# A change to a kernel

A Trainium2 kernel in raw Bass. Each change is traced through the code before it is run; then its result is given, and at the end why.

## The inputs

The reference program's inputs, by name, type and shape:

~~~text
x: float32 [8, 256, 512]
ctx_2048: float32 [8, 256, 512]
mask_BxS2_ff1: float32 [8, 256]
L0_xattn_Wq: float32 [512, 512]
L0_xattn_bq: float32 [512]
L0_xattn_Wk: float32 [512, 512]
L0_xattn_bk: float32 [512]
L0_xattn_Wv: float32 [512, 512]
L0_xattn_bv: float32 [512]
L0_xattn_Wqf: float32 [64, 32]
L0_xattn_Wkf: float32 [64, 32]
L0_xattn_Wo: float32 [512, 512]
L0_xattn_bo: float32 [512]
L0_ffn_w_gate: float32 [2048, 512]
L0_ffn_w_up: float32 [2048, 512]
L0_ffn_w_down: float32 [512, 2048]
L0_ffn_subln_weight: float32 [2048]
~~~

## The kernel

This version passes the check below. Parts that the changes do not touch are left out, as marked.

~~~python
from contextlib import ExitStack
import concourse.bass as bass
from concourse import mybir
F32 = mybir.dt.float32
F16 = mybir.dt.float16
BF16 = mybir.dt.bfloat16
I16 = mybir.dt.int16
I8 = mybir.dt.int8
ALU = mybir.AluOpType
ACT = mybir.ActivationFunctionType
AX_X = mybir.AxisListType.X
RADD = bass.bass_isa.ReduceOp.add
P = 128
B, S, H = 8, 256, 512
NH, HD, FD, FF = 16, 32, 64, 2048
T = B * S
NT = T // P
GT = 4
G = NT // GT
GN = GT * P
BPG = GN // S
TPB = S // P
KC = H // P
PAIRS = NH // 2
FK = FF // P
NC = 3 * KC
ROUND = 1.5 * 2.0 ** 23
CW = FF // 2
NCH = NC * FF // CW
CPM = NCH // 3
KVW = 2 * HD + 2
W_SCALE = 16.0
F_SCALE = 4.0
KV_DOWN = 2.0 ** -8
DEN_SCALE = W_SCALE * F_SCALE * 4.0
LN_EPS, SUB_EPS, CLIP_EPS, DEN_EPS = 1e-5, 1e-6, 1e-5, 1e-8
ORDER = (
# ... lines 38 to 44 left out
CHUNK_AFTER_ACT = [("F", 7), ("Q", 0), ("K", 0), ("K", 2), ("V", 0), ("T", 0), ("T", 1), ("T", 3)]
CHUNK_AFTER_DVE = [("Q", 0), ("Q", 2), ("K", 1), ("K", 3), ("N", 3), ("V", 2), ("T", 2), ("O", 2)]
WEIGH_AFTER = [("F", 7), ("Q", 0), ("Q", 1), ("Q", 2), ("K", 1), ("K", 2), ("K", 3), ("V", 0),
               ("T", 0), ("T", 1), ("T", 2), ("T", 3)]
STAGES = {
# ... lines 50 to 60 left out
PER = {s: sum(1 for o in ORDER if o[0] == s) for s in STAGES}
def bank(stage, i):
    return ORDER.index((stage, i)) % 8
def first_bank(stage, i):
    return "KV".index(stage) * KC + i
def before_in_bank(stage, i, first, last):
    at = ORDER.index((stage, i))
    for j in range(at - 1, -1, -1):
        if j % 8 == at % 8 and not (last and ORDER[j][0] in "KV"):
            return ORDER[j][0], 0, ORDER[j][1]
    if first:
        return "KV"[at % 8 // KC], 1, at % 8 % KC
    j = [j for j in range(len(ORDER)) if j % 8 == at % 8][-1]
    return ORDER[j][0], 1, ORDER[j][1]
class Chain:
    def __init__(self, eng, sem):
        self.eng, self.sem, self.base, self.turn, self.per, self.n = eng, sem, 0, None, 0, 0
    def start(self, turn=None, per=0, turns=1):
        self.turn, self.per, self.n, self.turns = turn, per, 0, turns
    def end(self):
        assert self.turn is None or self.n == self.per, (self.n, self.per)
        self.base += self.n * self.turns
    def __call__(self, instruction):
        self.n += 1
        instruction.then_inc(self.sem, 1)
        at = self.base + self.n
        if self.turn is not None:
            at = self.turn * self.per + at
        self.eng.wait_ge(self.sem, at)
def layer_kernel(nc, x, ctxT, maskT, wqT, wkT, wvT, woT, wqfT, wkfT, bqT, bkT, bv, bo, wffn, sublnw, out):
    with ExitStack() as top:
        def keep(name, shape, dt=F32):
            return top.enter_context(nc.sbuf_tensor(name, shape, dt))
        ps = top.enter_context(nc.psum_tensor("ps", [P, 8, 512], F32))
        xs = keep("xs", [P, NT, H])
# ... lines 96 to 99 left out
        identh = keep("identh", [P, P], BF16)
        wmean = keep("wmean", [P, 3])
        ln2 = SecondLN(keep, lambda name: top.enter_context(nc.semaphore(name)), xs, xq, xmax)
# ... lines 103 to 105 left out
def attention(nc, ps, xs, tern, ln2, ident, identh, wmean, x, ctxT, maskT, wqT, wkT, wvT, woT, wqfT, wkfT,
              bqT, bkT, bv, bo, wffn):
    with ExitStack() as ctx:
        def sb(name, shape, dt=F32):
            return ctx.enter_context(nc.sbuf_tensor(name, shape, dt))
        def sem(name):
            return ctx.enter_context(nc.semaphore(name))
# ... lines 113 to 187 left out
        @block.sync
        def _(sp):
            for c in range(KC):
                sp.dma_start(wf["k"][:, c], w_dram["k"][:, c]).then_inc(wk_in[c], 16)
            sp.dma_start(bqk[:, 0, :], bkT).then_inc(small_in, 16)
            sp.dma_start(bqk[:, 1, :], bqT).then_inc(small_in, 16)
            sp.dma_start(masks[:, :], maskT).then_inc(small_in, 16)
            bv_heads = bv.rearrange("(a s e) -> s a e", s=2, e=HD)
            for s in range(2):
                sp.dma_start(bvb[64 * s:64 * s + 64], bv_heads[s:s + 1].broadcast_to((64, PAIRS, HD)))\
                    .then_inc(small_in, 16)
            sp.dma_start(wf["v"], w_dram["v"]).then_inc(w_in["v"], 16)
            sp.wait_ge(feat_zero, 1)
            for i in range(4):
                for w, a in ((0, wkfT), (1, wqfT)):
                    sp.dma_start(featf[HD * i:HD * i + HD, w, FD * i:FD * i + FD], a).then_inc(feat_in, 16)
            sp.dma_start(xs[:, 0:GT, :], x_dram[0]).then_inc(x_in, 16)
            sp.dma_start(wf["q"], w_dram["q"]).then_inc(w_in["q"], 16)
            sp.dma_start(wf["o"], w_dram["o"]).then_inc(w_in["o"], 16)
            sp.wait_ge(x_in, 16)
            sp.dma_start(xs[:, GT:2 * GT, :], x_dram[1]).then_inc(x_in, 16)
            sp.wait_ge(w_low, 2)
            for c in range(NCH):
                if c >= 2:
                    sp.wait_ge(chunk_used, c - 1)
                sp.dma_start(wst[:, c % 2], wffn[c]).then_inc(chunk_in[c % 2], 16)
            def chunks(g, o):
                for j in range(CPM):
                    c = g * CPM + ((o - 1) * CPM + j)
                    sp.wait_ge(chunk_used, c + (NCH - 1))
                    sp.dma_start(wst[:, j % 2], wffn[bass.ds(c, 1)].rearrange("o p n -> (o p) n"))\
                        .then_inc(chunk_in[j % 2], 16)
            with sp.Fori(0, G - 2) as g:
                sp.wait_ge(x_in, g * 16 + 32)
                sp.dma_start(xs[:, bass.ds(g * GT + 2 * GT, GT), :],
                             x_dram[bass.ds(g + 2, 1)].rearrange("o p t h -> (o p) t h")).then_inc(x_in, 16)
                chunks(g, 1)
            chunks(0, G - 1)
        @block.gpsimd
        def _(pool):
            link = Chain(pool, pool_chain)
            link.start()
            nc.gpsimd.memset(featf, 0.0).then_inc(feat_zero, 1)
            nc.gpsimd.memset(magic[:, 0:1], ROUND).then_inc(ident_ok, 1)
            nc.gpsimd.memset(magic[:, 1:2], 1.0 - ROUND).then_inc(ident_ok, 1)
            pool.dma_start(bob[:, :], bo.rearrange("(a n) -> a n", a=1).broadcast_to((P, H))).then_inc(bo_in, 16)
            nc.gpsimd.memset(zero[:, :], 0.0)
            link(nc.gpsimd.memset(ident[:, :], 0.0))
            link(nc.gpsimd.affine_select(out=ident[:, :], in_=ident[:, :], compare_op=ALU.not_equal, fill=1.0,
                                         base=0, pattern=[[-1, P]], channel_multiplier=1))
            nc.gpsimd.tensor_copy(identh[:, :], ident[:, :]).then_inc(ident_ok, 1)
            nc.gpsimd.memset(kvf[:, :, :, :], 0.0).then_inc(ident_ok, 1)
            link.end()
            def mask_columns(g, o):
                for m, v in ((maskh, vh), (maskl, vl)):
                    nc.gpsimd.tensor_copy(v[:, :, :, 2 * HD], m[:, bass.ds(g * GT + o * GT, GT)].unsqueeze(2)
                                          .broadcast_to((P, GT, PAIRS))).then_inc(mask_cols, 1)
            def turn(g, o, last):
                if not last:
                    pool.wait_ge(ctx_in, g * 16 + (o * 16 + 16))
                    pool.wait_ge(filled["V"], g * GT + (o * GT + GT))
                    nc.gpsimd.tensor_tensor(ctxh[:, 0, :], ctxf[:, 0, :], zero[:, :].broadcast_to((P, GN)), ALU.add)\
                        .then_inc(ctx_high, 1)
                    for c in range(1, KC):
                        nc.gpsimd.tensor_scalar(ctxh[:, c, :], ctxf[:, c, :], 1.0, 0.0, ALU.mult, ALU.add)\
                            .then_inc(ctx_high, 1)
                    for c in range(KC):
                        pool.wait_ge(ctx_high, g * KC + ((o + 1) * KC + c + 1))
                        nc.gpsimd.tensor_tensor(ctxl[:, c, :], ctxf[:, c, :], ctxh[:, c, :], ALU.subtract)\
                            .then_inc(ctx_split, 1)
                pool.wait_ge(bo_in, 16)
                for t in range(GT):
                    pool.wait_ge(xn_ok, g * GT + (o * GT + t + 1))
                    xt = xs[:, bass.ds(g * GT + (o * GT + t), 1), :]
                    nc.gpsimd.tensor_tensor(xt, xt, bob[:, :].unsqueeze(1), ALU.add).then_inc(xb_ok, 1)
                if not last:
                    pool.wait_ge(filled["S"], g * 2 * BPG + (o + 1) * 2 * BPG)
                    mask_columns(g, o + 1)
            def load_ctx(g, source):
                pool.wait_ge(ctx_split, g)
                pool.dma_start(ctxf[:, :, :], source).then_inc(ctx_in, 16)
            load_ctx(KC, ctx_dram[1])
            pool.wait_ge(bias_ok, 4)
            mask_columns(0, 0)
            turn(0, 0, False)
            load_ctx(2 * KC, ctx_dram[2])
            pool.wait_ge(chunk_used, NCH)
            nc.gpsimd.partition_all_reduce(wtot[:, :], wsum[:, :], P, RADD).then_inc(tot_ok, 1)
            with pool.Fori(0, G - 3) as g:
                turn(g, 1, False)
                load_ctx(g * KC + 3 * KC, ctx_dram[bass.ds(g + 3, 1)].rearrange("o p c n -> (o p) c n"))
            turn(0, G - 2, False)
            turn(0, G - 1, True)
        @block.scalar
        def _(act):
            for c in range(KC):
                act.dma_start(ctxf[:, c], ctx_dram[0][:, c]).then_inc(ctx0_in[c], 16)
            for c in range(KC):
                act.wait_ge(wk_in[c], 16)
                nc.scalar.activation(wh["k"][:, c], wf["k"][:, c], ACT.Copy, scale=W_SCALE).then_inc(wk_high, 1)
                act.wait_ge(ctx0_in[c], 16)
                nc.scalar.activation(ctxh[:, c], ctxf[:, c], ACT.Copy).then_inc(ctx_high, 1)
            def weight(n):
                act.wait_ge(w_in[n], 16)
                nc.scalar.activation(wh[n][:, :, :], wf[n], ACT.Copy, scale=W_SCALE).then_inc(w_high, 1)
            def hi(stage, count, out, in_, func, **kw):
                act.wait_ge(filled[stage], count)
                nc.scalar.activation(out, in_, func, **kw).then_inc(high[stage], 1)
            def hi_k(m, count, b):
                hi("K", count, qkTh[:, m, :], ps[:, b, :], ACT.Identity, bias=bqk[:, 0, m:m + 1])
            def hi_v(t, count, b, col):
                hi("V", count, vh[:, t, :, 0:2 * HD], ps[:, b, :].rearrange("p (a e) -> p a e", a=PAIRS),
                   ACT.Copy, scale=masks[:, bass.ds(col, 1)])
            def root(var, ready, to, done, count):
                act.wait_ge(ready, count)
                nc.scalar.activation(to[:, :], var[:, :], ACT.Sqrt).then_inc(done, 1)
            def normalise(g, o, tiles):
                act.wait_ge(rstd_ok, g + (o + 1))
                for t in tiles:
                    nc.scalar.activation(xn[:, t % 2:t % 2 + 1, :], xs[:, bass.ds(g * GT + (o * GT + t), 1), :],
                                         ACT.Identity, bias=shift[:, t:t + 1], scale=rstd[:, t:t + 1])\
                        .then_inc(xn_ok, 1)
            weight("v")
            act.wait_ge(feat_in, 8 * 16)
            nc.scalar.activation(feath[:, :, :], featf, ACT.Copy, scale=F_SCALE).then_inc(feat_high, 1)
            root(lnv, ln_var, sd, ln_sd, 1)
            act.wait_ge(bias_ok, 4)
# ... lines 315 to 322 left out
            def turn(g, o, first, last):
                def n(per, count=0):
                    return g * per + (o * per + count)
                def weigh(chunks):
                    for c in chunks:
                        act.wait_ge(chunk_in[c % 2], 16 * (c // 2 + 1))
                        nc.scalar.activation(wst[:, c % 2], wst[:, c % 2], ACT.Abs,
                                             accum_out=wsum[:, c:c + 1]).then_inc(chunk_used, 1)
                def chunk(j):
                    if j == 0:
                        act.wait_ge(winv_ok, n(1))
                    act.wait_ge(chunk_in[j % 2], n(CPM // 2 * 16, 16 * (NCH // 2 - CPM // 2 + j // 2 + 1)))
                    nc.scalar.activation(wst[:, j % 2], wst[:, j % 2], ACT.Identity, bias=magic[:, 0:1],
                                         scale=winv_g[:, :]).then_inc(rounded, 1)
                    act.wait_ge(rounded, n(CPM, j + 1 - CPM))
                    nc.scalar.activation(wst[:, j % 2], wst[:, j % 2], ACT.Relu, bias=magic[:, 1:2])\
                        .then_inc(above, 1)
# ... lines 340 to 343 left out
                for stage, i in ORDER:
# ... lines 345 to 358 left out
                    elif stage == "R":
# ... lines 360 to 362 left out
                        if i == PAIRS - 1:
                            act.wait_ge(drained["S"], n(2 * BPG, 2 * BPG))
                            nc.scalar.activation(kvh[:, :], kvf[:, :], ACT.Copy).then_inc(kv_high, 1)
                    elif stage == "K":
                        if i == 0:
# ... lines 368 to 394 left out
        def _(dve):
# ... lines 396 to 403 left out
            def weight(n, count):
                dve.wait_ge(w_high, count)
                nc.vector.scalar_tensor_tensor(out=wl[n][:, :, :], in0=wf[n], scalar=W_SCALE,
                                               in1=wh[n][:, :, :], op0=ALU.mult, op1=ALU.subtract)\
                    .then_inc(w_low, 1)
            def low(stage, count, out, in0, in1, scalar, op0):
                dve.wait_ge(high[stage], count)
                nc.vector.scalar_tensor_tensor(out=out, in0=in0, scalar=scalar, in1=in1, op0=op0,
                                               op1=ALU.subtract).then_inc(drained[stage], 1)
            def low_k(m, count, b):
                low("K", count, qkTl[:, m, :], ps[:, b, :], qkTh[:, m, :], bqk[:, 0, m:m + 1], ALU.add)
            def low_v(t, count, b, col):
                low("V", count, vl[:, t, :, 0:2 * HD], ps[:, b, :].rearrange("p (a e) -> p a e", a=PAIRS),
                    vh[:, t, :, 0:2 * HD], masks[:, bass.ds(col, 1)], ALU.mult)
            def first_stats(g, o):
                dve.wait_ge(x_in, g * 16 + (o * 16 + 16))
                for t in range(GT):
                    nc.vector.bn_stats(st[:, t, :], xs[:, bass.ds(g * GT + (o * GT + t), 1), :])
                mean_and_variance(nc, dve, link, st, mv, lnv, ln_var)
            def first_ln(g, o):
                dve.wait_ge(ln_sd, g + (o + 1))
                newton(nc, link, sd, lnv, nt0, rstd)
                nc.vector.scalar_tensor_tensor(out=shift[:, :], in0=mv[:, :, 0], scalar=-1.0, in1=rstd[:, :],
                                               op0=ALU.mult, op1=ALU.mult).then_inc(rstd_ok, 1)
# ... lines 428 to 450 left out
            def turn(g, o, first, last):
                def n(per, count=0):
                    return g * per + (o * per + count)
                def chunk(j):
                    dve.wait_ge(above, n(CPM, j + 1 - CPM))
                    nc.vector.tensor_scalar(ternh[:, bass.ds(n(CPM, j - CPM), 1), :], wst[:, j % 2].unsqueeze(1),
                                            2.0, 1.0, ALU.min, ALU.subtract).then_inc(chunk_used, 1)
                def tile(t):
                    return xs[:, bass.ds(n(GT, t), 1), :]
                if not first:
                    nc.vector.tensor_copy(winv_g[:, :], winv[:, bass.ds(n(1, -1), 1)]).then_inc(winv_ok, 1)
                for stage, i in ORDER:
                    if stage == "X":
# ... lines 464 to 581 left out
        def _(pe):
            def products(acc, pairs, first=True, last=True):
                for n, (a, b) in enumerate(pairs):
                    mm = nc.tensor.matmul(acc, a, b, start=first and n == 0, stop=last and n == len(pairs) - 1)
                return mm
            def split(a, b):
                return [(a[0], b[0]), (a[0], b[1]), (a[1], b[0])]
            def channels_first(n, src, c, m):
                return split([w[:, c, m * P:(m + 1) * P] for w in (wh[n], wl[n])], [s[:, c, :] for s in src])
            def tokens_first(n, src, c, t):
                return split([s[:, c, t * P:(t + 1) * P] for s in src], [w[:, c, :] for w in (wh[n], wl[n])])
            def unit(g, stage, i, first, last):
# ... lines 594 to 610 left out
                elif stage in "XT":
# ... lines 612 to 614 left out
                    else:
                        pe.wait_ge(drained["N"], g * 2 * GT + 2 * i + 2)
                    src = xn if stage == "X" else o_tiles
                    for c in range(KC):
                        mm = nc.tensor.transpose(ps_bank[:, c * P:(c + 1) * P], src[:, i % 2, c * P:(c + 1) * P],
                                                 ident[:, :])
                elif stage == "F":
# ... lines 622 to 624 left out
                    for k in range(2):
                        mm = products(ps_bank[:, 256 * k:256 * k + 256], split(
                            [a[:, 2 * j + k, t * P:(t + 1) * P] for a in (qkTh, qkTl)],
                            [f[:, 0, :] for f in (feath, featl)]))
                elif stage == "R":
                    pe.wait_ge(drained["Q"], g * KC + i // 2 + 1)
                    k = i % 2
                    mm = products(ps_bank, split([f[:, 1, k * P:(k + 1) * P] for f in (feath, featl)],
                                                 [a[:, i // 2, :] for a in (qkTh, qkTl)]))
                elif stage == "S":
# ... lines 635 to 638 left out
                    for k in range(4):
                        a = 4 * j + k
                        mm = products(ps_bank[:, KVW * k:KVW * k + 2 * HD + 1], [
                            x for t in range(TPB * b, TPB * b + TPB)
                            for x in split([f[:, t, a * P:(a + 1) * P] for f in kf],
                                           [v[:, t, a, 0:2 * HD + 1] for v in (vh, vl)])])
                elif stage == "N":
# ... lines 646 to 648 left out
                    for k in range(4):
                        a = 4 * j + k
                        mm = products(ps_bank[:, KVW * k:KVW * k + KVW], split(
                            [f[:, a, t * P:(t + 1) * P] for f in qf], [m[:, t // TPB, a, :] for m in (kvh, kvl)]))
                mm.then_inc(filled[stage], 1)
            for c in range(KC):
                pe.wait_ge(wk_low, c + 1)
                pe.wait_ge(ctx_split, c + 1)
                for m in range(KC):
                    mm = products(ps[:, first_bank("K", m), :], channels_first("k", (ctxh, ctxl), c, m),
                                  c == 0, c == KC - 1)
                    if c == KC - 1:
                        mm.then_inc(filled["K"], 1)
            pe.wait_ge(w_low, 1)
            for t in range(GT):
# ... lines 664 to 673 left out
def mean_and_variance(nc, dve, link, stats, means, var, ready):
    dve.drain()
    for t in range(GT):
        i = nc.vector.bn_aggr(means[:, t, :], stats[:, t, :])
    link(i)
    nc.vector.tensor_scalar(var[:, :], means[:, :, 1], LN_EPS, None, ALU.add).then_inc(ready, 1)
class SecondLN:
    def __init__(self, keep, sem, xs, xq, xmax):
        self.xs, self.xq, self.xmax = xs, xq, xmax
        self.stats = keep("ln2_stats", [P, GT, 6])
        self.means = keep("ln2_means", [P, GT, 2])
        self.var, self.sd = keep("ln2_var", [P, GT]), keep("ln2_sd", [P, GT])
        self.t, self.rstd = keep("ln2_t", [P, GT]), keep("ln2_rstd", [P, GT])
        self.ends = keep("ln2_ends", [P, 2, GT])
        self.qscale = keep("ln2_qscale", [P, GT])
        self.var_ok, self.sd_ok = sem("ln2_var_ok"), sem("ln2_sd_ok")
    def statistics(self, nc, dve, g, o, t):
        dve.drain()
        tile = self.xs[:, bass.ds(g * GT + (o * GT + t), 1), :]
        nc.vector.bn_stats(self.stats[:, t, :], tile)
        nc.vector.tensor_reduce(self.ends[:, 0, t:t + 1], tile, AX_X, ALU.max)
        nc.vector.tensor_reduce(self.ends[:, 1, t:t + 1], tile, AX_X, ALU.min)
    def largest(self, nc, dve, link):
        ends, mean = self.ends, self.means[:, :, 0]
        mean_and_variance(nc, dve, link, self.stats, self.means, self.var, self.var_ok)
        nc.vector.tensor_tensor(ends[:, 0, :], ends[:, 0, :], mean, ALU.subtract)
        link(nc.vector.tensor_tensor(ends[:, 1, :], mean, ends[:, 1, :], ALU.subtract))
        link(nc.vector.tensor_tensor(ends[:, 0, :], ends[:, 0, :], ends[:, 1, :], ALU.max))
    def scale(self, nc, dve, link, g, o):
# ... lines 703 to 705 left out
        link(nc.vector.tensor_tensor(ends[:, 0, :], ends[:, 0, :], self.rstd[:, :], ALU.mult))
        nc.vector.tensor_scalar(self.xmax[:, bass.ds(g * GT + o * GT, GT)], ends[:, 0, :], CLIP_EPS, None, ALU.max)
        link(nc.vector.tensor_scalar(ends[:, 1, :], ends[:, 0, :], CLIP_EPS, None, ALU.max))
        link(nc.vector.reciprocal(q[:, :], ends[:, 1, :]))
        link(nc.vector.scalar_tensor_tensor(out=q[:, :], in0=q[:, :], scalar=127.0, in1=self.rstd[:, :],
                                            op0=ALU.mult, op1=ALU.mult))
    def quantise(self, nc, link, g, o, tiles):
        for t in tiles:
            at = bass.ds(g * GT + (o * GT + t), 1)
            i = nc.vector.tensor_scalar(self.xq[:, at, :], self.xs[:, at, :], self.means[:, t, 0:1],
                                        self.qscale[:, t:t + 1], ALU.subtract, ALU.mult)
        link(i)
def newton(nc, link, sd, var, t, rstd):
    link(nc.vector.reciprocal(rstd[:, :], sd[:, :]))
    link(nc.vector.tensor_tensor(t[:, :], rstd[:, :], rstd[:, :], ALU.mult))
    link(nc.vector.tensor_tensor(t[:, :], t[:, :], var[:, :], ALU.mult))
    link(nc.vector.tensor_scalar(t[:, :], t[:, :], -0.5, 1.5, ALU.mult, ALU.add))
    link(nc.vector.tensor_tensor(rstd[:, :], rstd[:, :], t[:, :], ALU.mult))
def ffn(nc, ps, xs, tern, xq, xmax, ln2, identh, wmean, sublnw, out):
    with ExitStack() as ctx:
        def sb(name, shape, dt=F32):
            return ctx.enter_context(nc.sbuf_tensor(name, shape, dt))
        def sem(name):
            return ctx.enter_context(nc.semaphore(name))
        NB = FF // 512
        subln = sb("subln", [P, FF])
        xqb = sb("xqb", [P, 2, H], BF16)
        xqT = sb("xqT", [P, 2, KC, P], BF16)
        relu = sb("relu", [P, 2, 512])
        relu2 = sb("relu2", [P, 2, 512])
        acts = sb("acts", [P, 2, FF])
        actg = sb("actg", [P, 2, FF])
        square = sb("square", [P, 2, FF // 2], BF16)
        aq = sb("aq", [P, 2, FF], I16)
        aqT = sb("aqT", [P, 2, FK, P], BF16)
        res = sb("res", [P, 2, H])
        cube = sb("cube", [P, NT])
        cube2 = sb("cube2", [P, NT])
        down_scale = sb("down_scale", [P, 1])
        k3 = sb("k3", [P, 1])
        ssq = sb("ssq", [P, 2, 2])
        amax = sb("amax", [P, 2, 2])
        mean2, var, sd = sb("mean2", [P, 1]), sb("var", [P, 1]), sb("sdf", [P, 1])
        nt, rstd, cr = sb("nt", [P, 1]), sb("rstdf", [P, 1]), sb("cr", [P, 1])
        mx, my, inv, qs = sb("mx", [P, 1]), sb("my", [P, 1]), sb("inv", [P, 1]), sb("qs", [P, 1])
        dq = sb("dq", [P, 2])
        subln_in = sem("subln_in")
        xqb_ok, L_filled, xqT_ok = sem("xqb_ok"), sem("L_filled"), sem("xqT_ok")
        G_filled, U_filled, relu_ok, relu2_ok = sem("G_filled"), sem("U_filled"), sem("relu_ok"), sem("relu2_ok")
        acts_ok, actg_ok, ssq_ok = sem("acts_ok"), sem("actg_ok"), sem("ssq_ok")
        var_ok, sd_ok, aq_ok = sem("var_ok"), sem("sd_ok"), sem("aq_ok")
        T_filled, aqT_ok, D_filled, res_ok = sem("T_filled"), sem("aqT_ok"), sem("D_filled"), sem("res_ok")
        out_done = [sem(f"out_done_{k}") for k in range(2)]
        chain = sem("ffn_chain")
        gate_w = [tern[:, c, :] for c in range(KC)]
        up_w = [tern[:, KC + c, :] for c in range(KC)]
        down_w = tern[:, 2 * KC:3 * KC, :].rearrange("p c (k n) -> p (c k) n", n=H)
        lbank = ps[:, 4, 0:H // 2].bitcast(BF16).rearrange("p (c n) -> p c n", c=KC)
        tbank = [ps[:, 5 + h, :].bitcast(BF16).rearrange("p (k n) -> p k n", n=P) for h in range(2)]
        tbank_i = [ps[:, 5 + h, :].bitcast(I16).rearrange("p (k n) -> p k n", n=P) for h in range(2)]
        out_dram = out.rearrange("(t p) h -> t p h", p=P)
        PEEL = 4
        def steps(eng, step, link=None, links=0):
            if link:
                link.start()
            for s0 in range(PEEL):
                step(0, s0)
            turns = (NT - PEEL) // 2 - 1
            if link:
                link.end()
            with eng.Fori(0, turns) as i:
                if link:
                    link.start(i, 2 * links, turns)
                step(i, PEEL)
                step(i, PEEL + 1)
                if link:
                    link.end()
            if link:
                link.start()
            for s0 in range(NT - 2, NT + 2):
                step(0, s0)
            if link:
                link.end()
        def counter(i, s0):
            def n(per, count=0):
                return i * (2 * per) + (s0 * per + count)
            return n
        block = ctx.enter_context(nc.Block())
        @block.sync
        def _(sp):
            sp.dma_start(subln[:, :], sublnw.rearrange("(a n) -> a n", a=1).broadcast_to((P, FF)))\
                .then_inc(subln_in, 16)
            def step(i, s0):
                if s0 < 2:
                    return
                n = counter(i, s0)
                sp.wait_ge(res_ok, n(1, -1))
                sp.dma_start(out_dram[bass.ds(n(1, -2), 1)].rearrange("o p h -> (o p) h"), res[:, s0 % 2, :])\
                    .then_inc(out_done[s0 % 2], 16)
            steps(sp, step)
            for k in range(2):
                sp.wait_ge(out_done[k], 16 * NT // 2)
        @block.gpsimd
        def _(pool):
            def to_bf16(i, s0):
                n = counter(i, s0)
                if s0 > 0:
                    pool.wait_ge(L_filled, n(1))
                nc.gpsimd.tensor_copy(xqb[:, (s0 + 1) % 2, :].unsqueeze(1), xq[:, bass.ds(n(1, 1), 1), :])\
                    .then_inc(xqb_ok, 1)
            nc.gpsimd.tensor_scalar(xqb[:, 0, :], xq[:, 0, :], 1.0, 0.0, ALU.mult, ALU.add).then_inc(xqb_ok, 1)
            pool.wait_ge(subln_in, 16)
            def step(i, s0):
                n = counter(i, s0)
                if s0 < NT - 1:
                    to_bf16(i, s0)
                if s0 >= NT:
                    return
                if s0 > 1:
                    pool.wait_ge(aq_ok, n(1, -1))
                for c in range(NB):
                    q = slice(512 * c, 512 * c + 512)
                    pool.wait_ge(acts_ok, n(NB, c + 1))
                    nc.gpsimd.tensor_tensor(actg[:, s0 % 2, q], acts[:, s0 % 2, q], subln[:, q], ALU.mult)\
                        .then_inc(actg_ok, 1)
            steps(pool, step)
        @block.scalar
        def _(act):
            def x_turned(i, s0):
                n = counter(i, s0)
                if s0 > 0:
                    act.wait_ge(U_filled, n(NB))
                act.wait_ge(L_filled, n(1, 2))
                nc.scalar.activation(xqT[:, (s0 + 1) % 2], lbank, ACT.Copy).then_inc(xqT_ok, 1)
            x_turned(0, -1)
            def step(i, s0):
                n = counter(i, s0)
                def quarter(c):
                    act.wait_ge(G_filled, n(NB, c + 1))
                    if s0 > 0 or c >= 2:
                        act.wait_ge(relu2_ok, n(NB, c - 1))
                    nc.scalar.activation(relu[:, c % 2, :], ps[:, 2 * (c % 2), :], ACT.Relu).then_inc(relu_ok, 1)
                    act.wait_ge(relu_ok, n(NB, c + 1))
                    if s0 > 0 or c >= 2:
                        act.wait_ge(acts_ok, n(NB, c - 1))
                    nc.scalar.activation(relu2[:, c % 2, :], relu[:, c % 2, :], ACT.Square).then_inc(relu2_ok, 1)
                def squares(h):
                    act.wait_ge(acts_ok, n(NB, 2 * h + 2))
                    if s0 > 0:
                        act.wait_ge(ssq_ok, n(2, h - 1))
                    nc.scalar.activation(square[:, h], acts[:, s0 % 2, FF // 2 * h:FF // 2 * h + FF // 2],
                                         ACT.Square, accum_out=ssq[:, s0 % 2, h:h + 1]).then_inc(ssq_ok, 1)
                if s0 < NT:
                    quarter(0)
                    quarter(1)
                    quarter(2)
                    if s0 < NT - 1:
                        x_turned(i, s0)
                    squares(0)
                    quarter(3)
                if s0 < NT:
                    squares(1)
                if 0 < s0 <= NT:
                    if s0 >= 3:
                        act.wait_ge(D_filled, n(1, -2))
                    for h in range(2):
                        act.wait_ge(T_filled, n(2, h - 1))
                        nc.scalar.activation(aqT[:, (s0 - 1) % 2, 8 * h:8 * h + 8, :], tbank_i[h], ACT.Copy)\
                            .then_inc(aqT_ok, 1)
                if s0 < NT:
                    act.wait_ge(var_ok, n(1, 1))
                    nc.scalar.activation(sd[:, :], var[:, :], ACT.Sqrt).then_inc(sd_ok, 1)
                if s0 == 0:
                    act.wait_ge(ln2.var_ok, G)
                    nc.scalar.activation(ln2.sd[:, :], ln2.var[:, :], ACT.Sqrt).then_inc(ln2.sd_ok, 1)
            steps(act, step)
        @block.vector
        def _(dve):
            link = Chain(dve, chain)
            def cubes(c):
                link(nc.vector.tensor_tensor(cube[:, c], xmax[:, c], xmax[:, c], ALU.mult))
                link(nc.vector.tensor_tensor(cube[:, c], cube[:, c], xmax[:, c], ALU.mult))
                link(nc.vector.tensor_scalar(cube[:, c], cube[:, c], k3[:, 0:1], None, ALU.mult))
                link(nc.vector.tensor_tensor(cube2[:, c], cube[:, c], cube[:, c], ALU.mult))
                link(nc.vector.tensor_scalar(cube2[:, c], cube2[:, c], 1.0 / FF, None, ALU.mult))
            link.start()
            link(nc.vector.tensor_tensor(k3[:, :], wmean[:, 0:1], wmean[:, 0:1], ALU.mult))
            link(nc.vector.tensor_scalar(k3[:, :], k3[:, :], wmean[:, 1:2], 127.0 ** -3, ALU.mult, ALU.mult))
            nc.vector.tensor_scalar(down_scale[:, :], wmean[:, 2:3], 1.0 / 127.0, None, ALU.mult)
            cubes(slice(0, NT - GT))
            ln2.statistics(nc, dve, 0, G - 1, 2)
            ln2.statistics(nc, dve, 0, G - 1, 3)
            link.end()
            def step(i, s0):
                n = counter(i, s0)
                k = s0 % 2
                def multiply(c):
                    dve.wait_ge(relu2_ok, n(NB, c + 1))
                    dve.wait_ge(U_filled, n(NB, c + 1))
                    nc.vector.tensor_tensor(acts[:, k, 512 * c:512 * c + 512], relu2[:, c % 2, :],
                                            ps[:, 2 * (c % 2) + 1, :], ALU.mult).then_inc(acts_ok, 1)
                def largest(h):
                    dve.wait_ge(actg_ok, n(NB, 2 * h + 2))
                    return nc.vector.tensor_reduce(amax[:, k, h:h + 1],
                                                   actg[:, k, FF // 2 * h:FF // 2 * h + FF // 2], AX_X,
                                                   ALU.max, apply_absolute_value=True)
                if s0 < NT:
                    multiply(0)
                if 0 < s0 <= NT:
                    if s0 > 2:
                        dve.wait_ge(T_filled, n(2, -4))
                    nc.vector.tensor_scalar(aq[:, 1 - k, :], actg[:, 1 - k, :], qs[:, 0:1], None, ALU.mult)\
                        .then_inc(aq_ok, 1)
                if s0 < NT:
                    multiply(1)
                if s0 > 1:
                    dve.wait_ge(D_filled, n(1, -1))
                    if s0 >= NT:
                        dve.wait_ge(aq_ok, NT)
                    if s0 > 3:
                        dve.wait_ge(out_done[k], i * 16 + 16 * (s0 // 2 - 1))
                    nc.vector.scalar_tensor_tensor(out=res[:, k:k + 1, :], in0=ps[:, 7, :].unsqueeze(1),
                                                   scalar=dq[:, k:k + 1], in1=xs[:, bass.ds(n(1, -2), 1), :],
                                                   op0=ALU.mult, op1=ALU.add).then_inc(res_ok, 1)
                if s0 >= NT:
                    return
                if s0 == 0:
                    ln2.largest(nc, dve, link)
                if s0 == 1:
                    ln2.scale(nc, dve, link, 0, G - 1)
                if s0 == 2:
                    ln2.quantise(nc, link, 0, G - 1, range(GT))
# ... lines 938 to 942 left out
                dve.wait_ge(ssq_ok, n(2, 2))
                col = bass.ds(n(1), 1)
                link(nc.vector.tensor_scalar(mean2[:, :], ssq[:, k, 0:1], ssq[:, k, 1:2], None, ALU.add))
                nc.vector.tensor_scalar(var[:, :], mean2[:, :], cube2[:, col], SUB_EPS, ALU.mult, ALU.add)\
                    .then_inc(var_ok, 1)
                link(largest(1))
                nc.vector.tensor_tensor(mx[:, :], amax[:, k, 0:1], amax[:, k, 1:2], ALU.max)
                dve.wait_ge(sd_ok, n(1, 1))
                link(nc.vector.reciprocal(rstd[:, :], sd[:, :]))
                link(nc.vector.scalar_tensor_tensor(out=nt[:, :], in0=rstd[:, :], scalar=rstd[:, 0:1],
                                                    in1=var[:, :], op0=ALU.mult, op1=ALU.mult))
                link(nc.vector.tensor_scalar(nt[:, :], nt[:, :], -0.5, 1.5, ALU.mult, ALU.add))
                link(nc.vector.scalar_tensor_tensor(out=cr[:, :], in0=nt[:, :], scalar=rstd[:, 0:1],
                                                    in1=cube[:, col], op0=ALU.mult, op1=ALU.mult))
                link(nc.vector.tensor_scalar(my[:, :], mx[:, :], cr[:, 0:1], CLIP_EPS, ALU.mult, ALU.max))
                nc.vector.tensor_tensor(dq[:, k:k + 1], my[:, :], down_scale[:, :], ALU.mult)
                link(nc.vector.reciprocal(inv[:, :], my[:, :]))
                link(nc.vector.tensor_scalar(qs[:, :], inv[:, :], 127.0, cr[:, 0:1], ALU.mult, ALU.mult))
            steps(dve, step, link, 9)
        @block.tensor
        def _(pe):
            def turn_x(i, s0):
                n = counter(i, s0)
                if s0 >= 0:
                    pe.wait_ge(xqT_ok, n(1, 1))
                pe.wait_ge(xqb_ok, n(1, 2))
                for c in range(KC):
                    mm = nc.tensor.transpose(lbank[:, c, :], xqb[:, (s0 + 1) % 2, c * P:(c + 1) * P], identh[:, :])
                mm.then_inc(L_filled, 1)
            turn_x(0, -1)
            def step(i, s0):
                n = counter(i, s0)
                def gate_up(c):
                    pe.wait_ge(xqT_ok, n(1, 1))
                    for weights, b, free, fill in ((gate_w, 0, relu_ok, G_filled), (up_w, 1, acts_ok, U_filled)):
                        if s0 > 0 or c >= 2:
                            pe.wait_ge(free, n(NB, c - 1))
                        for k in range(KC):
                            mm = nc.tensor.matmul(ps[:, 2 * (c % 2) + b, :], xqT[:, s0 % 2, k, :],
                                                  weights[k][:, 512 * c:512 * c + 512], start=(k == 0),
                                                  stop=(k == KC - 1))
                        mm.then_inc(fill, 1)
                if s0 < NT:
                    gate_up(0)
                    gate_up(1)
                if s0 > 1:
                    if s0 > 2:
                        pe.wait_ge(res_ok, n(1, -2))
                    for k in range(FK):
                        pe.wait_ge(aqT_ok, n(2, k // 8 - 3))
                        mm = nc.tensor.matmul(ps[:, 7, :], aqT[:, s0 % 2, k, :], down_w[:, k, :],
                                              start=(k == 0), stop=(k == FK - 1))
                    mm.then_inc(D_filled, 1)
                if s0 < NT:
                    gate_up(2)
                if s0 < NT - 1:
                    turn_x(i, s0)
                if 0 < s0 <= NT:
                    pe.wait_ge(aq_ok, n(1))
                    if s0 > 1:
                        pe.wait_ge(aqT_ok, n(2, -2))
                    for h in range(2):
                        for k in range(8):
                            mm = nc.tensor.transpose(
                                tbank[h][:, k, :],
                                aq[:, (s0 - 1) % 2, (8 * h + k) * P:(8 * h + k + 1) * P].bitcast(BF16),
                                identh[:, :])
                        mm.then_inc(T_filled, 1)
                if s0 < NT:
                    gate_up(3)
            steps(pe, step)
def kernel(**inputs):
    import numpy as np
    import concourse.bacc as bacc
    from concourse.bass_utils import run_bass_kernel_spmd
    a = {k.removeprefix("L0_xattn_").removeprefix("L0_ffn_"): np.asarray(v) for k, v in inputs.items()}
    def cols(v):
        return np.ascontiguousarray(v.reshape(-1, P).T)
    def blocks(w):
        return w.reshape(KC, P, FF // CW, CW).transpose(0, 2, 1, 3).reshape(CPM, P, CW)
    down = a["w_down"].T.reshape(KC, FK // KC, P, H).transpose(0, 2, 1, 3).reshape(KC * P, FF)
    arrays = {
        "x": a["x"].reshape(T, H),
        "ctxT": a["ctx_2048"].reshape(T, H).T,
        "maskT": cols(a["mask_BxS2_ff1"].reshape(T)),
        "wqT": a["Wq"].T, "wkT": a["Wk"].T, "wvT": a["Wv"].T, "woT": a["Wo"].T,
        "wqfT": a["Wqf"].T, "wkfT": a["Wkf"].T,
        "bqT": cols(a["bq"]), "bkT": cols(a["bk"]), "bv": a["bv"], "bo": a["bo"],
        "wffn": np.concatenate([blocks(a["w_gate"].T), blocks(a["w_up"].T), blocks(down)]),
        "sublnw": a["subln_weight"],
    }
    arrays = {k: np.ascontiguousarray(v) for k, v in arrays.items()}
    nc = bacc.Bacc("TRN2", target_bir_lowering=False, num_devices=1)
    aps = {k: nc.dram_tensor(f"in_{k}", v.shape, F32, kind="ExternalInput").ap() for k, v in arrays.items()}
    out = nc.dram_tensor("out", (T, H), F32, kind="ExternalOutput").ap()
    layer_kernel(nc, out=out, **aps)
    r = run_bass_kernel_spmd(nc, [{f"in_{k}": v for k, v in arrays.items()}], core_ids=[0])
    return r.results[0]["out"].reshape(B, S, H)
~~~

## The check

Each version is built for the chip and then run in the instruction-level simulator with its race detector on. The run must end, and the outputs must be finite and agree with the reference within bounds. A version can fail by a data race, a semaphore race, a deadlock, NaN or inf, wrong values, a read of memory that it has not written, or a refusal by the build. The simulator fills memory that was never written with NaN and refuses most reads of bytes that still belong to an earlier tile.

## Change 1, to the kernel above

~~~diff
--- before.py
+++ after.py
@@ -737,6 +737,7 @@
         actg = sb("actg", [P, 2, FF])
         square = sb("square", [P, 2, FF // 2], BF16)
         aq = sb("aq", [P, 2, FF], I16)
+        aqTi = sb("aqTi", [P, 2, FK, P], I16)
         aqT = sb("aqT", [P, 2, FK, P], BF16)
         res = sb("res", [P, 2, H])
         cube = sb("cube", [P, NT])
@@ -748,23 +749,23 @@
         mean2, var, sd = sb("mean2", [P, 1]), sb("var", [P, 1]), sb("sdf", [P, 1])
         nt, rstd, cr = sb("nt", [P, 1]), sb("rstdf", [P, 1]), sb("cr", [P, 1])
         mx, my, inv, qs = sb("mx", [P, 1]), sb("my", [P, 1]), sb("inv", [P, 1]), sb("qs", [P, 1])
-        dq = sb("dq", [P, 2])
+        dq = sb("dq", [P, NT])
         subln_in = sem("subln_in")
-        xqb_ok, L_filled, xqT_ok = sem("xqb_ok"), sem("L_filled"), sem("xqT_ok")
+        xqb_ok, x0_filled, x0_ok = sem("xqb_ok"), sem("x0_filled"), sem("x0_ok")
+        xqT_in = [sem(f"xqT_in_{k}") for k in range(2)]
+        aqTi_in = [sem(f"aqTi_in_{k}") for k in range(2)]
         G_filled, U_filled, relu_ok, relu2_ok = sem("G_filled"), sem("U_filled"), sem("relu_ok"), sem("relu2_ok")
         acts_ok, actg_ok, ssq_ok = sem("acts_ok"), sem("actg_ok"), sem("ssq_ok")
         var_ok, sd_ok, aq_ok = sem("var_ok"), sem("sd_ok"), sem("aq_ok")
-        T_filled, aqT_ok, D_filled, res_ok = sem("T_filled"), sem("aqT_ok"), sem("D_filled"), sem("res_ok")
+        aqT_ok, D_filled, res_ok = sem("aqT_ok"), sem("D_filled"), sem("res_ok")
         out_done = [sem(f"out_done_{k}") for k in range(2)]
         chain = sem("ffn_chain")
         gate_w = [tern[:, c, :] for c in range(KC)]
         up_w = [tern[:, KC + c, :] for c in range(KC)]
         down_w = tern[:, 2 * KC:3 * KC, :].rearrange("p c (k n) -> p (c k) n", n=H)
-        lbank = ps[:, 4, 0:H // 2].bitcast(BF16).rearrange("p (c n) -> p c n", c=KC)
-        tbank = [ps[:, 5 + h, :].bitcast(BF16).rearrange("p (k n) -> p k n", n=P) for h in range(2)]
-        tbank_i = [ps[:, 5 + h, :].bitcast(I16).rearrange("p (k n) -> p k n", n=P) for h in range(2)]
+        x0_bank = ps[:, 7, 0:H // 2].bitcast(BF16).rearrange("p (c n) -> p c n", c=KC)
         out_dram = out.rearrange("(t p) h -> t p h", p=P)
-        PEEL = 4
+        PEEL = 6
         def steps(eng, step, link=None, links=0):
             if link:
                 link.start()
@@ -782,7 +783,7 @@
                     link.end()
             if link:
                 link.start()
-            for s0 in range(NT - 2, NT + 2):
+            for s0 in range(NT - 2, NT + 3):
                 step(0, s0)
             if link:
                 link.end()
@@ -790,18 +791,21 @@
             def n(per, count=0):
                 return i * (2 * per) + (s0 * per + count)
             return n
+        def turned(i, t0):
+            return i * 16 + 16 * (t0 // 2 + 1)
+        def x_turned(i, t0):
+            return i * 16 + 16 * ((t0 + 1) // 2)
         block = ctx.enter_context(nc.Block())
         @block.sync
         def _(sp):
             sp.dma_start(subln[:, :], sublnw.rearrange("(a n) -> a n", a=1).broadcast_to((P, FF)))\
                 .then_inc(subln_in, 16)
             def step(i, s0):
-                if s0 < 2:
-                    return
                 n = counter(i, s0)
-                sp.wait_ge(res_ok, n(1, -1))
-                sp.dma_start(out_dram[bass.ds(n(1, -2), 1)].rearrange("o p h -> (o p) h"), res[:, s0 % 2, :])\
-                    .then_inc(out_done[s0 % 2], 16)
+                if s0 > 2:
+                    sp.wait_ge(res_ok, n(1, -2))
+                    sp.dma_start(out_dram[bass.ds(n(1, -3), 1)].rearrange("o p h -> (o p) h"),
+                                 res[:, (s0 - 3) % 2, :]).then_inc(out_done[(s0 - 3) % 2], 16)
             steps(sp, step)
             for k in range(2):
                 sp.wait_ge(out_done[k], 16 * NT // 2)
@@ -809,8 +813,10 @@
         def _(pool):
             def to_bf16(i, s0):
                 n = counter(i, s0)
-                if s0 > 0:
-                    pool.wait_ge(L_filled, n(1))
+                if s0 == 1:
+                    pool.wait_ge(x0_filled, 1)
+                if s0 > 1:
+                    pool.wait_ge(xqT_in[(s0 - 1) % 2], x_turned(i, s0 - 1))
                 nc.gpsimd.tensor_copy(xqb[:, (s0 + 1) % 2, :].unsqueeze(1), xq[:, bass.ds(n(1, 1), 1), :])\
                     .then_inc(xqb_ok, 1)
             nc.gpsimd.tensor_scalar(xqb[:, 0, :], xq[:, 0, :], 1.0, 0.0, ALU.mult, ALU.add).then_inc(xqb_ok, 1)
@@ -831,20 +837,15 @@
             steps(pool, step)
         @block.scalar
         def _(act):
-            def x_turned(i, s0):
-                n = counter(i, s0)
-                if s0 > 0:
-                    act.wait_ge(U_filled, n(NB))
-                act.wait_ge(L_filled, n(1, 2))
-                nc.scalar.activation(xqT[:, (s0 + 1) % 2], lbank, ACT.Copy).then_inc(xqT_ok, 1)
-            x_turned(0, -1)
+            act.wait_ge(x0_filled, 1)
+            nc.scalar.activation(xqT[:, 0], x0_bank, ACT.Copy).then_inc(x0_ok, 1)
             def step(i, s0):
                 n = counter(i, s0)
                 def quarter(c):
                     act.wait_ge(G_filled, n(NB, c + 1))
                     if s0 > 0 or c >= 2:
                         act.wait_ge(relu2_ok, n(NB, c - 1))
-                    nc.scalar.activation(relu[:, c % 2, :], ps[:, 2 * (c % 2), :], ACT.Relu).then_inc(relu_ok, 1)
+                    nc.scalar.activation(relu[:, c % 2, :], ps[:, c % 2, :], ACT.Relu).then_inc(relu_ok, 1)
                     act.wait_ge(relu_ok, n(NB, c + 1))
                     if s0 > 0 or c >= 2:
                         act.wait_ge(acts_ok, n(NB, c - 1))
@@ -858,21 +859,31 @@
                 if s0 < NT:
                     quarter(0)
                     quarter(1)
+                if s0 < NT - 1 and s0 > 0:
+                    act.wait_ge(U_filled, n(NB))
+                if s0 < NT - 1:
+                    act.wait_ge(xqb_ok, n(1, 2))
+                if s0 < NT:
+                    squares(0)
+                if s0 < NT - 1:
+                    act.dma_start_transpose(xqT[:, (s0 + 1) % 2], xqb[:, (s0 + 1) % 2, :])\
+                        .then_inc(xqT_in[(s0 + 1) % 2], 16)
+                if 0 < s0 <= NT:
+                    act.wait_ge(aq_ok, n(1))
+                if 2 < s0 <= NT:
+                    act.wait_ge(aqT_ok, n(1, -2))
+                if 1 < s0 <= NT + 1:
+                    act.wait_ge(aqTi_in[s0 % 2], turned(i, s0 - 2))
+                    if s0 > 3:
+                        act.wait_ge(D_filled, n(1, -3))
+                    nc.scalar.activation(aqT[:, s0 % 2], aqTi[:, s0 % 2], ACT.Copy).then_inc(aqT_ok, 1)
+                if 0 < s0 <= NT:
+                    act.dma_start_transpose(aqTi[:, (s0 - 1) % 2], aq[:, (s0 - 1) % 2, :])\
+                        .then_inc(aqTi_in[(s0 - 1) % 2], 16)
+                if s0 < NT:
                     quarter(2)
-                    if s0 < NT - 1:
-                        x_turned(i, s0)
-                    squares(0)
                     quarter(3)
-                if s0 < NT:
                     squares(1)
-                if 0 < s0 <= NT:
-                    if s0 >= 3:
-                        act.wait_ge(D_filled, n(1, -2))
-                    for h in range(2):
-                        act.wait_ge(T_filled, n(2, h - 1))
-                        nc.scalar.activation(aqT[:, (s0 - 1) % 2, 8 * h:8 * h + 8, :], tbank_i[h], ACT.Copy)\
-                            .then_inc(aqT_ok, 1)
-                if s0 < NT:
                     act.wait_ge(var_ok, n(1, 1))
                     nc.scalar.activation(sd[:, :], var[:, :], ACT.Sqrt).then_inc(sd_ok, 1)
                 if s0 == 0:
@@ -903,7 +914,7 @@
                     dve.wait_ge(relu2_ok, n(NB, c + 1))
                     dve.wait_ge(U_filled, n(NB, c + 1))
                     nc.vector.tensor_tensor(acts[:, k, 512 * c:512 * c + 512], relu2[:, c % 2, :],
-                                            ps[:, 2 * (c % 2) + 1, :], ALU.mult).then_inc(acts_ok, 1)
+                                            ps[:, 2 + c, :], ALU.mult).then_inc(acts_ok, 1)
                 def largest(h):
                     dve.wait_ge(actg_ok, n(NB, 2 * h + 2))
                     return nc.vector.tensor_reduce(amax[:, k, h:h + 1],
@@ -913,19 +924,18 @@
                     multiply(0)
                 if 0 < s0 <= NT:
                     if s0 > 2:
-                        dve.wait_ge(T_filled, n(2, -4))
+                        dve.wait_ge(aqTi_in[1 - k], turned(i, s0 - 3))
                     nc.vector.tensor_scalar(aq[:, 1 - k, :], actg[:, 1 - k, :], qs[:, 0:1], None, ALU.mult)\
                         .then_inc(aq_ok, 1)
                 if s0 < NT:
                     multiply(1)
-                if s0 > 1:
-                    dve.wait_ge(D_filled, n(1, -1))
-                    if s0 >= NT:
-                        dve.wait_ge(aq_ok, NT)
-                    if s0 > 3:
-                        dve.wait_ge(out_done[k], i * 16 + 16 * (s0 // 2 - 1))
-                    nc.vector.scalar_tensor_tensor(out=res[:, k:k + 1, :], in0=ps[:, 7, :].unsqueeze(1),
-                                                   scalar=dq[:, k:k + 1], in1=xs[:, bass.ds(n(1, -2), 1), :],
+                if s0 > 2:
+                    dve.wait_ge(D_filled, n(1, -2))
+                    if s0 > 4:
+                        dve.wait_ge(out_done[1 - k], i * 16 + 16 * ((s0 - 3) // 2))
+                    nc.vector.scalar_tensor_tensor(out=res[:, 1 - k:2 - k, :], in0=ps[:, 7 - k, :].unsqueeze(1),
+                                                   scalar=dq[:, bass.ds(n(1, -3), 1)],
+                                                   in1=xs[:, bass.ds(n(1, -3), 1), :],
                                                    op0=ALU.mult, op1=ALU.add).then_inc(res_ok, 1)
                 if s0 >= NT:
                     return
@@ -955,60 +965,45 @@
                 link(nc.vector.scalar_tensor_tensor(out=cr[:, :], in0=nt[:, :], scalar=rstd[:, 0:1],
                                                     in1=cube[:, col], op0=ALU.mult, op1=ALU.mult))
                 link(nc.vector.tensor_scalar(my[:, :], mx[:, :], cr[:, 0:1], CLIP_EPS, ALU.mult, ALU.max))
-                nc.vector.tensor_tensor(dq[:, k:k + 1], my[:, :], down_scale[:, :], ALU.mult)
+                nc.vector.tensor_tensor(dq[:, col], my[:, :], down_scale[:, :], ALU.mult)
                 link(nc.vector.reciprocal(inv[:, :], my[:, :]))
                 link(nc.vector.tensor_scalar(qs[:, :], inv[:, :], 127.0, cr[:, 0:1], ALU.mult, ALU.mult))
             steps(dve, step, link, 9)
         @block.tensor
         def _(pe):
-            def turn_x(i, s0):
-                n = counter(i, s0)
-                if s0 >= 0:
-                    pe.wait_ge(xqT_ok, n(1, 1))
-                pe.wait_ge(xqb_ok, n(1, 2))
-                for c in range(KC):
-                    mm = nc.tensor.transpose(lbank[:, c, :], xqb[:, (s0 + 1) % 2, c * P:(c + 1) * P], identh[:, :])
-                mm.then_inc(L_filled, 1)
-            turn_x(0, -1)
+            pe.wait_ge(xqb_ok, 1)
+            for c in range(KC):
+                mm = nc.tensor.transpose(x0_bank[:, c, :], xqb[:, 0, c * P:(c + 1) * P], identh[:, :])
+            mm.then_inc(x0_filled, 1)
             def step(i, s0):
                 n = counter(i, s0)
                 def gate_up(c):
-                    pe.wait_ge(xqT_ok, n(1, 1))
-                    for weights, b, free, fill in ((gate_w, 0, relu_ok, G_filled), (up_w, 1, acts_ok, U_filled)):
-                        if s0 > 0 or c >= 2:
-                            pe.wait_ge(free, n(NB, c - 1))
+                    if s0 == 0:
+                        pe.wait_ge(x0_ok, 1)
+                    else:
+                        pe.wait_ge(xqT_in[s0 % 2], x_turned(i, s0))
+                    for weights, b, free, back, fill in ((gate_w, c % 2, relu_ok, 2, G_filled),
+                                                         (up_w, 2 + c, acts_ok, NB, U_filled)):
+                        if s0 > 0 or c >= back:
+                            pe.wait_ge(free, n(NB, c + 1 - back))
                         for k in range(KC):
-                            mm = nc.tensor.matmul(ps[:, 2 * (c % 2) + b, :], xqT[:, s0 % 2, k, :],
+                            mm = nc.tensor.matmul(ps[:, b, :], xqT[:, s0 % 2, k, :],
                                                   weights[k][:, 512 * c:512 * c + 512], start=(k == 0),
                                                   stop=(k == KC - 1))
                         mm.then_inc(fill, 1)
                 if s0 < NT:
                     gate_up(0)
                     gate_up(1)
-                if s0 > 1:
-                    if s0 > 2:
-                        pe.wait_ge(res_ok, n(1, -2))
+                if s0 > 2:
+                    if s0 > 4:
+                        pe.wait_ge(res_ok, n(1, -4))
+                    pe.wait_ge(aqT_ok, n(1, -2))
                     for k in range(FK):
-                        pe.wait_ge(aqT_ok, n(2, k // 8 - 3))
-                        mm = nc.tensor.matmul(ps[:, 7, :], aqT[:, s0 % 2, k, :], down_w[:, k, :],
-                                              start=(k == 0), stop=(k == FK - 1))
+                        mm = nc.tensor.matmul(ps[:, 6 + (s0 - 3) % 2, :], aqT[:, (s0 - 3) % 2, k, :],
+                                              down_w[:, k, :], start=(k == 0), stop=(k == FK - 1))
                     mm.then_inc(D_filled, 1)
                 if s0 < NT:
                     gate_up(2)
-                if s0 < NT - 1:
-                    turn_x(i, s0)
-                if 0 < s0 <= NT:
-                    pe.wait_ge(aq_ok, n(1))
-                    if s0 > 1:
-                        pe.wait_ge(aqT_ok, n(2, -2))
-                    for h in range(2):
-                        for k in range(8):
-                            mm = nc.tensor.transpose(
-                                tbank[h][:, k, :],
-                                aq[:, (s0 - 1) % 2, (8 * h + k) * P:(8 * h + k + 1) * P].bitcast(BF16),
-                                identh[:, :])
-                        mm.then_inc(T_filled, 1)
-                if s0 < NT:
                     gate_up(3)
             steps(pe, step)
 def kernel(**inputs):
~~~

### Trace

1. Hunks in order.
- Buffers: `aqTi` [P,2,16,128] I16 is added; `dq` grows from 2 to 16 columns.
- Semaphores: `L_filled`, `xqT_ok` and `T_filled` go; `x0_filled`, `x0_ok`, `xqT_in[2]` and `aqTi_in[2]` come.
- PSUM: `lbank` and `tbank` go; `x0_bank` is in bank 7.
- Loop: `PEEL` 6, tail up to step 18, helpers `turned` and `x_turned`.
- sync: stores tile s0-3.
- gpsimd: new guard on `xqb`.
- scalar: two DMA transposes, one `aqT` copy per tile, gate banks 0 and 1, reordered squares.
- vector: up banks 2 to 5, new `aq` guard, result three steps late from banks 6 and 7.
- tensor: only tile 0 of x is transposed; down product moves to step t+3.

2. Space. `aqTi` adds 2*16*128*2 = 8192 bytes per partition. The listed large ffn tiles sum to 86016, `xs` is 32768. `tern` as 12*2048 two-byte values would be 49152. Even an fp32 `xq` (32768) gives 200704, plus small tiles, against about 208 KiB = 212992. The exact total cannot be formed since `layer_kernel` is partly left out, but no overflow appears.

3. Loop bounds. `turns = (16-6)//2 - 1 = 4`, so peeled steps 0..5, loop steps 6..13, tail 14..18. Every step appears once. Slot parity survives, since each trip advances two steps. The printed linked calls in a steady vector step are mean2, `largest(1)`, rstd, nt, nt, cr, my, inv, qs: nine, matching `steps(dve, step, link, 9)`. The diff adds and removes no link.

4. Is the x transpose read and written in order? Tile 0: gpsimd increments `xqb_ok` to 1, PE fills `x0_bank`, ACT copies it to `xqT[:, 0]`, PE waits `x0_ok` 1. For tile s0+1, ACT waits `xqb_ok` s0+2. That is the initial increment plus steps 0..s0. The destination slot was last read by step s0-1's matmuls, and `U_filled` at 4*s0 covers them. At s0=0 slot 1 is fresh; at s0=1 slot 0 needs `U_filled` 4, all of step 0.

5. `x_turned`: tile 1 gives 16 on semaphore 1, tile 2 gives 16 on semaphore 0, tile 3 gives 32, tile 4 gives 32. In the loop, step 6, i=1 (tile 8) gives 16+16*3 = 64, the fourth transpose on semaphore 0 (tiles 2,4,6,8). The last, tile 15, gives 128 on semaphore 1, its eighth. Values match.

6. Can two DMAs in flight fill one count? The next user of `xqT_in[k]` is tile t+2. Its issue needs `xqb_ok` for t+2, which gpsimd gives only after waiting for tile t on the same semaphore. PE's earlier wait is behind `U_filled`. Each full 16 belongs to one DMA. The same gpsimd wait protects `xqb` from being overwritten while the DMA reads it; at s0=1 `x0_filled` protects slot 0 from PE's read.

7. `aq` and `aqTi`. DVE writes tile s0-1 in step s0, slot 1-k, after `aqTi_in[1-k]` reaches `turned(s0-3)`. For s0=3 that is tile 0, 16, slot 0. For s0=7, tile 4, 48, the third in slot 0. For s0=16, tile 13, 112, the seventh in slot 1. ACT issues tile s0-1 after `aq_ok` s0. The destination slot was last read by the copy of tile s0-3, whose count is s0-2, exactly the `aqT_ok` wait. Since `aq_ok` comes after DVE's own wait on that semaphore and ACT waited for tile s0-3 one step earlier, increments do not mix.

8. `aqT` and the down product. ACT copies tile s0-2 into slot s0%2 after `turned(i, s0 - 2)`. That slot was last read by tile s0-4's product, count s0-3, the `D_filled` wait from s0=4 on. PE at s0 uses tile s0-3 after `aqT_ok` s0-2. At s0=18 that is 16; the last copy is in step 17, tile 15.

9. Result. Tile s0-3 is in bank 6+(s0-3)%2; DVE reads bank 7-k: step 3 bank 6, step 4 bank 7, step 18 bank 7. PE reuses a bank after `res_ok` s0-4, which counts tile s0-5. Bank 7 also held `x0_bank`; its ACT read is behind `x0_ok`, which PE waited for in step 0. `out_done[1-k]` at step 5 wants 16, one earlier store of slot 0; at step 18 it wants 112, seven earlier stores. Stores run over steps 3..18, eight per slot, so the final 128 is met.

10. Gate and up banks. Gate alternates 0 and 1 with `relu_ok` two back. Up quarter c owns bank 2+c; its previous reader's count is 4(s0-1)+c+1 = 4*s0+c-3, the new wait. At s0=0 the banks are fresh. No bank is shared between gate, up, down and x0 without a wait.

11. Removed waits. `T_filled` and `L_filled` leave with their banks. The tail `dve.wait_ge(aq_ok, NT)` also goes. Did it order `dq`? The column of tile 15 is written in step 15, followed by linked reciprocal and `qs` on the same strict-FIFO queue, whose waits finish before step 16. Each tile now owns a column, so no overwrite exists either. `actg` keeps its `aq_ok` guard, and `acts` is freed by `actg_ok` and `ssq_ok`.

12. Deadlock. ACT in step s0 waits in `squares(0)` for DVE's `multiply(1)`. DVE before it waits for tile s0-3's transpose, issued in ACT step s0-2. The `aq_ok` wait is met before `multiply(1)`. The copy waits for a DMA issued in step s0-1 and for PE's product in step s0-1. PE's product waits for ACT's copy in step s0-1 and DVE's result in step s0-2. DVE's result waits for PE's product of the same step, which needs neither `multiply(2)` nor quarter 2. gpsimd's `to_bf16` needs a transpose from ACT step s0-2. No cycle closes.

13. Transpose legality. Both dtypes are two bytes and match, destination is SBUF, 128 partitions, issue is from ACT, which is HWDGE. All transposes share one issuing stream, so the Trainium skill's warning about corruption between two transposing streams does not arise. Outputs are [128,4,128] and [128,16,128] from [128,512] and [128,2048]; blockwise order would match `xqT[:, s0 % 2, k, :]` and the old layout. The Trainium skill does not say how the builder treats a three-dimensional output.

14. Weighing. No printed line yields an unordered access or wrong count. The riskiest access is the DMA transpose into `aqTi`, closed by `act.wait_ge(aqT_ok, n(1, -2))` and `act.wait_ge(aq_ok, n(1))`. What remains is the builder's acceptance and layout of the transpose. The forecast is a pass.

Verdict before the run: it passes the check (chance of passing: 80 in 100).

### Result

The version passed the check.

## Why change 1 passed

A near version failed with a data race:

~~~text
RaceCondition: Single-core race (core 0)
WRITE(res) without proper synchronization with prior op READ(res) that updates out_done_1 to 16, but this WRITE only waited on out_done_1 >= 0. The prior op is SDMA packets on HWDGE queue of SP (qSPDynamicHW) engines 0,1,2,3,4,5,6,7,8,9,10,11,12,13,14,15 (#74 on engine 0).
Prior Instruction I-3864 :  SP DMACopy out=[dt.float32@out_set:R[SP_tmp_3862][[512, 128], [1, 512]], R64[SP_bcreg1_lo:SP_bcreg1_hi]] in=[dt.float32@res_set+512:[[1024, 128], [1, 512]], R64[SP_bcreg1_lo:SP_bcreg1_hi]] queue=qSPDynamicHW mode=Copy oob_is_err=True cce_op=AluOpType.bypass single_packet=False ant_dge_precooked=True  update:S[out_done_1]+=16
[cut]
~~~

From that version to this one:

~~~diff
--- before.py
+++ after.py
@@ -766,5 +766,5 @@
         x0_bank = ps[:, 7, 0:H // 2].bitcast(BF16).rearrange("p (c n) -> p c n", c=KC)
         out_dram = out.rearrange("(t p) h -> t p h", p=P)
-        PEEL = 4
+        PEEL = 6
         def steps(eng, step, link=None, links=0):
             if link:
~~~

The rule comes from the code. `steps` calls `step` while the program is being built, so a guard such as `if s0 > 4` is decided once per loop body, from the `s0` passed in and not from the trip `i`. The store pipeline now runs three steps late, and the guard on reusing `res` became `s0 > 4`.

With `PEEL = 6` the loop bodies are `s0` 6 and 7, so both carry the wait. Body 6 asks for `i * 16 + 16`: at i=0, tile 3 takes slot 1 after the one earlier store of that slot (tile 1). Body 7 asks for `i * 16 + 32`: tile 4 takes slot 0 after tiles 0 and 2.

With `PEEL = 4` the bodies are 4 and 5. Body 4 needs no wait on trip 0, when slot 1 is fresh, so the guard drops it on every trip. On trip 1 the same body is step 6 and overwrites slot 1 unguarded. The message names that gap: a `WRITE(res)` that only waited on `out_done_1 >= 0`, against the SP store reading `res_set+512`, which is slot 1. The message does not print the writer; it is likely body 4's `scalar_tensor_tensor`.

The earlier kernel was safe with `PEEL = 4`, because its guard was `s0 > 3`.

On a chip. No chip run of this version is shown, and a pass in the simulator leaves that open.

The trace in hindsight. Steps 4 to 10 decided it, with buffer-reuse counts that hold on recount. Step 3 counted that "Every step appears once" but did not ask whether each `if s0 > ...` has one answer for all trips of a body, which is what `PEEL` 6 secures. Step 9 tested `out_done` at steps 5 and 18, both outside the loop, so the riskiest line was closed only at its ends. The result settles for the simulator the doubt of steps 13 and 14, that the builder takes the three-dimensional transpose output and lays it out as read. Step 2 could not form the space total, since `layer_kernel` is partly left out; the build passing settles it.

To carry over. When a change deepens a pipeline whose guards are Python tests on the step number, check that the peel covers every threshold, so that each guard in a loop body is right for all trips, and test the reuse wait at trips 0 and 1 of the loop.
